# A change to a kernel

A Trainium2 kernel in raw Bass. Each change is traced through the code before it is run; then its result is given, and at the end why.

## The inputs

From the reference program:

~~~python
kernel_name = 'mk_recurrent_d2_jaxref_r8_12aa4e'
~~~

The reference program's inputs, by name, type and shape:

~~~text
L0_attn_x: float32 [1, 2048, 128]
L0_attn_Wq: float32 [128, 128]
L0_attn_bq: float32 [128]
L0_attn_Wk: float32 [128, 32]
L0_attn_bk: float32 [32]
L0_attn_Wv: float32 [128, 32]
L0_attn_bv: float32 [32]
L0_attn_ln_g: float32 [128]
L0_attn_ln_b: float32 [128]
L0_attn_Wo: float32 [128, 128]
L0_attn_bo: float32 [128]
L0_ffn_gate_W: float32 [128, 8]
L0_ffn_W1: float32 [8, 128, 64]
L0_ffn_b1: float32 [8, 64]
L0_ffn_W2: float32 [8, 64, 128]
L0_ffn_b2: float32 [8, 128]
L0_ffn_Ws1: float32 [128, 64]
L0_ffn_bs1: float32 [64]
L0_ffn_Ws2: float32 [64, 128]
L0_ffn_bs2: float32 [128]
L0_ffn_route_scale: float32 []
L1_attn_Wq: float32 [128, 128]
L1_attn_bq: float32 [128]
L1_attn_Wk: float32 [128, 128]
L1_attn_bk: float32 [128]
L1_attn_Wv: float32 [128, 128]
L1_attn_bv: float32 [128]
L1_attn_Wo: float32 [128, 128]
L1_attn_bo: float32 [128]
L1_ffn_router_w: float32 [64, 128]
L1_ffn_w_gate: float32 [64, 128, 96]
L1_ffn_w_up: float32 [64, 128, 96]
L1_ffn_w_down: float32 [64, 96, 128]
L1_ffn_ws_gate_up: float32 [128, 192]
L1_ffn_ws_down: float32 [96, 128]
~~~

## The kernel

This version passes the check below. Parts that the changes do not touch are left out, as marked.

~~~python
import numpy as np
import concourse.bass as bass
from concourse import mybir
from contextlib import ExitStack
FP32 = mybir.dt.float32
BF16 = mybir.dt.bfloat16
I32 = mybir.dt.int32
U32 = mybir.dt.uint32
ALU = mybir.AluOpType
ACT = mybir.ActivationFunctionType
AX = mybir.AxisListType
P = 128
T = 2048
D = 128
NT = T // P
CH = 512
NC = T // CH
TPC = CH // P
H = 16
HD = D // H
KV0 = 4
NG = 4
HPG = H // NG
VW = HD + 1
E0, F0 = 8, 64
# ... lines 26 to 31 stand in the diff
NU = H * NC * MP
V2 = VW * VW
LN_EPS = 1e-5
MASKED = -1e30
YAT_TOP = 1.1
YAT_A = 2.1 * 2.1
YAT_B = 2 * 2.1 - YAT_TOP
IN_SHAPES = {
    "x": (T, D), "Wq0": (D, D), "bq0": (1, D), "Wk0": (D, KV0 * HD), "bk0": (1, KV0 * HD),
# ... lines 41 to 47 left out
def two_layers(nc, ins, out, scratch, lin):
    ctx = ExitStack()
    with ctx:
        def sb(name, shape, dt=FP32):
            return ctx.enter_context(nc.sbuf_tensor(name, shape, dt))
        def sem(name):
            return ctx.enter_context(nc.semaphore(name))
        bank = [ctx.enter_context(nc.psum_tensor(f"bank{i}", [P, CH], FP32)) for i in range(4)]
        pair_bank = [ctx.enter_context(nc.psum_tensor(f"pair_bank{i}", [P, 2, CH], FP32)) for i in range(2)]
        X = sb("X", [P, NT, D])
        XN = sb("XN", [P, NT, D])
        XNT = sb("XNT", [P, T])
        QFT = sb("QFT", [P, H // 2, T], BF16)
        KFT = sb("KFT", [P, H // 2, T], BF16)
        Q32 = sb("Q32", [P, NT, D])
        K32 = sb("K32", [P, NT, D])
        VA = sb("VA", [P, NT, H * VW + 32 - VW])
        WORK = sb("WORK", [P, 2, HPG * 2 * CH])
        SG = sb("SG", [P, NT, D])
        AO = Q32
        ident = sb("ident", [P, P])
# ... lines 69 to 75 stand in the diff
        st = sb("st", [P, NT, 6])
        mv = sb("mv", [P, NT, 2])
        nrm = sb("nrm", [P, 4, NT * H * 2])
        OT = nrm[:, 0:2, :]
# ... lines 80 to 94 left out
        wsgu, wsd = sb("wsgu", [D, 2 * F1]), sb("wsd", [F1, D])
        wgu0 = sb("wgu0", [D, 2 * 2 * JB * F1])
        G32 = sb("G32", [P, H * VW])
        GC = sb("GC", [1, H * VW])
        work = WORK[:, :, :].rearrange("p a b -> p (a b)")
# ... lines 100 to 113 left out
        xn = XN[:].rearrange("p t n -> p (t n)")
        split_rest = [XN[:, 0:2 * TPC, :], XNT[:, 0:2 * CH].rearrange("p (t n) -> p t n", n=D)]
        PW = work[:, 0:NPW * UB * CH].rearrange("p (b u n) -> p b u n", b=NPW, u=UB)
        NUM = work[:, NPW * UB * CH:].rearrange("p (t h n) -> p t h n", t=NT, h=H)
        DEN = nrm[:, 3, 0:NT * H].rearrange("p (t h) -> p t h", h=H)
        TS = nrm[0:V2, 0:2, :]
        a0, a1, a2 = np.cumsum([0, 2 * CH, 2 * TPC * V2]).tolist()
        UCOPY = XNT[:, a0:a1].rearrange("p (b n) -> p b n", b=2)
        TT = XNT[:, a1:a2].rearrange("p (b n) -> p b n", b=2)
# ... lines 123 to 146 stand in the diff
        def sems(*names):
            return {n: sem(n) for n in names}
        S = sems(
# ... lines 150 to 158 stand in the diff
                "staged", "dup_staged", "featT_psum", "qfeat_evac", "kfeat_evac",
                "scores", "probs", "sums", "sums_evac", "sumsT", "ao_ready", "lnT_psum", "lnT_ready",
                "y_psum", "y_used", "x_done")}
            for i in range(2)]
        F = sems("gates_psum", "sig_ready", "gates_ready", "gateT_psum", "gateT_ready", "h_psum", "h_act",
# ... lines 164 to 170 stand in the diff
                 "matrices", "combined")
        x_rows = ins["x"].rearrange("(t p) d -> p t d", p=P)
        out_rows = out.rearrange("(t p) d -> p t d", p=P)
        scratch_rows = scratch.rearrange("(t p) n -> p t n", p=P)
        wg_v = ins["w_gate"].rearrange("d (h j f) -> d h j f", h=2, j=NJ)
        wu_v = ins["w_up"].rearrange("d (h j f) -> d h j f", h=2, j=NJ)
        wd_v = ins["w_down"].rearrange("f (h j d) -> f h j d", h=2, j=NJ)
        NJB = NJ // JB
        WEIGHTS = [
            (wqkv0[:, 0:D], ins["Wq0"]), (wqkv0[:, D:D + 32], ins["Wk0"]), (wqkv0[:, D + 32:D + 64], ins["Wv0"]),
            (bqkv0[:, 0:D], ins["bq0"]), (bqkv0[:, D:D + 32], ins["bk0"]), (bqkv0[:, D + 32:D + 64], ins["bv0"]),
            (gate_w[:], ins["gate_W"]), (rscale[:], ins["route_scale"].to_broadcast([P, 1])),
# ... lines 183 to 196 left out
        def yat_units(c):
            return [[(2 * m, 0, CH), (2 * m + 1, CH, CH)] for m in range(NT // 2)]
        UNITS = [causal_units, yat_units]
        KSTEPS = [[(n, k) for n, (c, g) in enumerate(STEPS) for k in range(len(UNITS[l](c)))] for l in range(2)]
# ... lines 201 to 206 left out
        PIECES = (("logits", 0), ("logits", 1), ("values", 0), ("values", 1), ("logits", 2), ("values", 2),
                  ("logits", 3), ("values", 3))
        NPC = len(PIECES)
# ... lines 210 to 216 stand in the diff
        block = ctx.enter_context(nc.Block())
        @block.sync
        def _(sp):
            for c in range(NC):
                sp.dma_start(X[:, c * TPC:(c + 1) * TPC, :], x_rows[:, c * TPC:(c + 1) * TPC, :]).then_inc(x_in[c], 16)
            for dst, src in WEIGHTS:
                sp.dma_start(dst, src).then_inc(S["weights_in"], 16)
            sp.wait_ge(L[1]["xn_ready"], NC)
            sp.dma_start(scratch_rows[:, :, 0:D], XN[:, :, :]).then_inc(S["moe_rows_out"], 16)
            sp.wait_ge(R["route_ready"], 1)
            sp.dma_start(scratch_rows[:, :, D:D + E1], EX).then_inc(S["moe_rows_out"], 16)
            for b in range(NJB):
                if b >= len(wgu):
                    sp.wait_ge(R["gu_psum"], b - len(wgu) + 1)
                for h in range(2):
                    sp.dma_start(wgu[b % len(wgu)][:, 0, h], wg_v[:, h, b * JB:(b + 1) * JB, :]).then_inc(gu_in[b % len(wgu)], 16)
                    sp.dma_start(wgu[b % len(wgu)][:, 1, h], wu_v[:, h, b * JB:(b + 1) * JB, :]).then_inc(gu_in[b % len(wgu)], 16)
                if b >= len(wdn):
                    sp.wait_ge(R["y_psum"], b - len(wdn) + 1)
                for h in range(2):
                    sp.dma_start(wdn[b % len(wdn)][:, h], wd_v[:, h, b * JB:(b + 1) * JB, :]).then_inc(dn_in[b % len(wdn)], 16)
            sp.wait_ge(N1["g_ready"], 1)
            for h in range(H):
                sp.dma_start(lin[h:h + 1, 0:HD * VW].rearrange("a (i j) -> (a i) j", j=VW),
                             G32[h * HD:(h + 1) * HD, h * VW:(h + 1) * VW]).then_inc(S["linear_out"], 16)
            sp.dma_start(lin[:, HD * VW:V2].rearrange("h (a j) -> a h j", a=1), GC[:].rearrange("p (h j) -> p h j", j=VW)).then_inc(S["linear_out"], 16)
            sp.wait_ge(S["linear_out"], 16 * (H + 1))
            sp.wait_ge(R["onehot"], NT)
            sp.dma_start(LROW, lin.rearrange("(a h) n -> a h n", a=1).to_broadcast([P, H, V2])).then_inc(S["linear_in"], 16)
            for c in range(NC):
                sp.wait_ge(L[1]["x_done"], c + 1)
                sp.dma_start(out_rows[:, c * TPC:(c + 1) * TPC, :], X[:, c * TPC:(c + 1) * TPC, :]).then_inc(S["out_stored"], 16)
            sp.wait_ge(S["out_stored"], 16 * NC)
        @block.gpsimd
        def _(pool):
            n_pool = [0]
            def step(ins_):
                n_pool[0] += 1
                ins_.then_inc(S["pool_step"], 1)
                pool.wait_ge(S["pool_step"], n_pool[0])
            pool.memset(ident[:], 0.0)
# ... lines 258 to 261 left out
            pool.memset(ones_col[:], 1.0)
            pool.memset(gsel[:], 0.0)
            pool.memset(gateT, 0.0)
# ... lines 265 to 271 stand in the diff
                                   pattern=[[-1, P]], channel_multiplier=1)
            pool.affine_select(out=mask_qk[:], in_=mask_qk[:], compare_op=ALU.is_ge, fill=MASKED, base=0,
# ... lines 274 to 290 stand in the diff
                if l == 0:
                    for b in range(2):
                        last = pool.memset(KF[:, b, :, 0:nk * 64].rearrange("p t (h n) -> p t h n", n=64)[:, :, :, 0:2], 1.0)
                else:
# ... lines 295 to 297 left out
                    for _ in range(3):
                        bits = np.frombuffer(np.float32(rest).tobytes(), np.uint32)[0]
                        part = np.frombuffer(np.uint32(bits & 0xFFFF0000).tobytes(), np.float32)[0]
                        parts.append(float(part))
# ... lines 302 to 305 left out
            def duplicates(l):
                nk = H if l else KV0
                for c in range(NC):
                    pool.wait_ge(L[l]["staged"], c + 1)
                    q = QF[:, c % 2].rearrange("p t (h n) -> p (t h) n", n=64)
                    if l == 0:
                        pool.tensor_copy(q[:, :, 16:24], q[:, :, 8:16])
                        pool.tensor_copy(q[:, :, 32:40], q[:, :, 8:16])
                    pool.tensor_copy(q[:, :, 48:56], q[:, :, 24:32])
                    k = KF[:, c % 2, :, 0:nk * 64].rearrange("p t (h n) -> p t h n", n=64)
                    pool.tensor_copy(k[:, :, :, 24:32], k[:, :, :, 8:16])
                    pool.tensor_copy(k[:, :, :, 40:48], k[:, :, :, 8:16])
                    pool.tensor_copy(k[:, :, :, 48:56], k[:, :, :, 16:24]).then_inc(L[l]["dup_staged"], 1)
            init_stage(0)
            duplicates(0)
# ... lines 321 to 333 stand in the diff
            def pair_matrices(h):
                if h >= 1:
                    pool.wait_ge(Y["matrices"], h)
                if h >= 2:
                    pool.wait_ge(Y["sums"], NC * MP * (h - 1))
                V3 = VA[:, :, h * VW:(h + 1) * VW].rearrange("p (m b) j -> p m b j", b=2)
                K3 = K32[:, :, h * HD:(h + 1) * HD].rearrange("p (m b) i -> p m b i", b=2)
                m_ = MM[:, h % 2].rearrange("p m (i j) -> p m i j", j=VW)
                t_ = MT.rearrange("p m (i j) -> p m i j", j=VW)
                for b, dst in ((0, m_), (1, t_)):
                    pool.tensor_tensor(dst[:, :, 0:HD, :], V3[:, :, b, :].unsqueeze(2).to_broadcast([P, MP, HD, VW]),
                                       K3[:, :, 1 - b, :].unsqueeze(3).to_broadcast([P, MP, HD, VW]), ALU.mult)
                    last = pool.tensor_scalar(dst[:, :, HD, :], V3[:, :, b, :], YAT_TOP, None, ALU.mult)
                step(last)
                pool.tensor_tensor(MM[:, h % 2], MM[:, h % 2], MT, ALU.add).then_inc(Y["matrices"], 1)
            def combine(i):
# ... lines 350 to 362 left out
                pool.tensor_tensor(DEN[:, ts, h], t_[:, :, 0, HD], t_[:, :, HD, HD], ALU.add).then_inc(Y["combined"], 1)
# ... lines 364 to 370 left out
        def _(act):
            def norm(l):
                act.wait_ge(L[l]["var_ready"], 1)
                act.activation(nrm[:, 1, 0:NT], nrm[:, 0, 0:NT], ACT.Sqrt).then_inc(L[l]["std_ready"], 1)
                for c in range(NC):
                    act.wait_ge(L[l]["xnT_psum"], c + 1)
                    act.copy(XNT[:, c * CH:(c + 1) * CH], bank[c % 2][:]).then_inc(L[l]["xnT_ready"], 1)
            def evacuate_qkv(l, scale, nk, tiles, src_of, done):
                for t in tiles:
                    src = src_of(t)
# ... lines 381 to 383 left out
                    act.copy(VA[:, t, 0:nk * VW].rearrange("p (h n) -> p h n", n=VW)[:, :, 0:HD],
                             src[:, D + nk * HD:D + 2 * nk * HD].rearrange("p (h n) -> p h n", n=HD)).then_inc(L[l][done], 1)
            def evacuate_features(l, c):
                for t in range(c * TPC, (c + 1) * TPC):
                    act.wait_ge(L[l]["featT_psum"], t + 1)
                    src = pair_bank[t % 2][:, 0, :].bitcast(BF16).rearrange("p (a n) -> p a n", n=P)
                    act.copy(QFT[:, :, t * P:(t + 1) * P], src).then_inc(L[l]["qfeat_evac"], 1)
            def duplicates(c):
                act.wait_ge(L[1]["staged"], c + 1)
                q = QF[:, c % 2].rearrange("p t (h n) -> p (t h) n", n=64)
                act.copy(q[:, :, 16:24], q[:, :, 8:16])
                act.copy(q[:, :, 32:40], q[:, :, 8:16]).then_inc(N1["dup_queries"], 1)
# ... lines 396 to 401 left out
            for c in range(NC):
                act.wait_ge(F["gateT_psum"], c + 1)
                act.copy(gateT[0:E0, c * CH:(c + 1) * CH], bank[c % 2][0:E0, :]).then_inc(F["gateT_ready"], 1)
            def ffn_out(c):
                i = down_step(c)
                act.wait_ge(F["h_psum"], i + 1)
                act.copy(SG[:, c * TPC:(c + 1) * TPC, :], bank[i % 2][:].rearrange("p (t n) -> p t n", n=D)).then_inc(F["h_act"], 1)
# ... lines 409 to 419 left out
            def m_rows(n):
                c, g = STEPS[n]
                act.wait_ge(M["mT_psum"], n + 1)
                src = bank[3][:, :].bitcast(BF16).rearrange("p (a n) -> p a n", n=CH)
                act.copy(QFT[0:2, 2 * g:2 * g + 2, c * CH:(c + 1) * CH], src[0:2]).then_inc(M["m_rows_a"], 1)
# ... lines 425 to 438 left out
            def end_layer(l):
                for c in range(NC):
# ... lines 441 to 444 left out
                    else:
                        act.copy(XNT[:, c * CH:(c + 1) * CH], bank[c % 2][:]).then_inc(L[l]["lnT_ready"], 1)
            act.wait_ge(L[0]["ao_ready"], len(STEPS))
            act.activation(SG[:], SG[:], ACT.Silu).then_inc(F["ffn_silu"], 1)
            act.wait_ge(L[0]["ao_ready"], len(STEPS) + 1)
            act.activation(nrm[:, 1, 0:NT], nrm[:, 0, 0:NT], ACT.Sqrt).then_inc(L[0]["std_ready"], 1)
            end_layer(0)
            norm(1)
            for b in range(2):
                act.wait_ge(R["logits_psum"], b + 1)
                act.copy(LG[:, 8 * b:8 * b + 8, :], bank[b][:].rearrange("p (t e) -> p t e", e=E1)).then_inc(R["logits_evac"], 1)
            pair_side = lambda t: pair_bank[t % 2][:, 0, :]
            evacuate_qkv(1, 1.0, H, range(0, 8), pair_side, "even_evac")
# ... lines 458 to 473 stand in the diff
                    act.wait_ge(R["sh_ready"], NC)
# ... lines 475 to 484 stand in the diff
                act.activation(SG[:, t, :], bank[t % 2][:, 0:D], ACT.Silu).then_inc(R["z_silu"], 1)
            for c in range(NC):
                evacuate_features(1, c)
                if c + 2 < NC:
                    duplicates(c + 2)
            act.preload_act_table_set("natural_log_exp_and_others")
            def evacuate_pair_sums(i):
# ... lines 492 to 494 left out
                act.copy(TS[:, i % 2, :], bank[i % 2][0:V2, :]).then_inc(Y["sums_evac"], 1)
            def evacuate_transposed(i):
# ... lines 497 to 499 left out
                act.copy(TT[:, i % 2, :], bank[2 + i % 2][:, 0:TPC * V2]).then_inc(Y["sumsT_evac"], 1)
# ... lines 501 to 518 left out
        def _(dve):
            n_dve = [0]
            def step(ins_):
                n_dve[0] += 1
                ins_.then_inc(S["dve_step"], 1)
                dve.wait_ge(S["dve_step"], n_dve[0])
# ... lines 525 to 528 left out
            def refine(n, add):
                v, s, r, y = (nrm[:, i, 0:n] for i in range(4))
                step(dve.tensor_scalar(s, s, 1e-30, None, ALU.max))
                step(dve.reciprocal(r, s))
                step(dve.tensor_tensor(y, v, r, ALU.mult))
                step(dve.tensor_tensor(y, y, s, ALU.add))
                step(dve.tensor_scalar(y, y, 0.5, add, ALU.mult, ALU.add))
                step(dve.reciprocal(y, y))
# ... lines 537 to 543 left out
            def layernorm(l, src, dst, var_sem, std_wait, done_sem):
                step(dve.tensor_scalar(nrm[:, 0, 0:NT], mv[:, :, 1], LN_EPS, None, ALU.add))
                dve.sem_inc(var_sem, 1)
# ... lines 547 to 553 left out
            def evacuate_odd(l, scale, nk):
                for t in range(1, NT, 2):
                    src = bank[1]
# ... lines 557 to 559 left out
                    dve.tensor_copy(VA[:, t, 0:nk * VW].rearrange("p (h n) -> p h n", n=VW)[:, :, 0:HD],
                                    src[:, D + nk * HD:D + 2 * nk * HD].rearrange("p (h n) -> p h n", n=HD)).then_inc(L[l]["odd_evac"], 1)
# ... lines 562 to 581 left out
            def evacuate_kfeatures(l, nk, c):
                for t in range(c * TPC, (c + 1) * TPC):
                    dve.wait_ge(L[l]["featT_psum"], t + 1)
                    src = pair_bank[t % 2][:, 1, :].bitcast(BF16)[:, 0:nk * 64].rearrange("p (a n) -> p a n", n=P)
                    if l == 0:
                        dve.tensor_copy(KFT[0:64, 0:nk:2, t * P:(t + 1) * P], src[0:64])
                        dve.tensor_copy(KFT[64:128, 1:nk:2, t * P:(t + 1) * P], src[64:128]).then_inc(L[l]["kfeat_evac"], 1)
                    else:
                        dve.tensor_copy(KFT[:, 0:nk // 2, t * P:(t + 1) * P], src).then_inc(L[l]["kfeat_evac"], 1)
# ... lines 591 to 594 left out
            dve.wait_ge(S["consts"], 1)
            evacuate_odd(0, float(HD) ** -0.5, KV0)
            dve.wait_ge(F["sig_ready"], 1)
            dve.wait_ge(S["weights_in"], ALL_WEIGHTS)
# ... lines 599 to 610 left out
            dve.tensor_tensor(gatew[:], small[:, :, 16:24],
                              nrm[:, 1, 0:NT].unsqueeze(2).to_broadcast([P, NT, E0]), ALU.mult).then_inc(F["gates_ready"], 1)
            for c in range(NC):
                for m in range(NM - 1):
# ... lines 615 to 617 left out
                    dve.tensor_tensor(HT(c, m), HT(c, m), bank[2 + i % 2][:], ALU.mult).then_inc(F["h_gated"], 1)
# ... lines 619 to 622 left out
            def maxima(n, lo, hi):
                for i in range(lo, hi):
# ... lines 625 to 629 left out
                    dve.reduce_max(MX[:, n % 2, hd * TPC + qt, kc:kc + 1], bank[u % 2][:, 0:w], AX.X).then_inc(M["max_done"], 1)
            def minus_max(n):
# ... lines 632 to 643 left out
                src = bank[3][:, :].bitcast(BF16).rearrange("p (a n) -> p a n", n=CH)
                dve.tensor_copy(QFT[64:66, 2 * g:2 * g + 2, c * CH:(c + 1) * CH], src[64:66]).then_inc(M["m_rows_b"], 1)
# ... lines 646 to 650 left out
            def normalize(l, n):
                c, g = STEPS[n]
                dve.wait_ge(L[l]["sumsT"], n + 1)
                src = bank[3][:].rearrange("p (t h n) -> p t h n", t=TPC, n=32)
# ... lines 655 to 661 left out
                dve.tensor_tensor(dst, src[:, :, :, 0:HD], den.unsqueeze(3).to_broadcast([P, TPC, HPG, HD]),
                                  ALU.mult).then_inc(L[l]["ao_ready"], 1)
# ... lines 664 to 678 left out
            def add_branches(l, stride):
                for t in range(NT):
                    dve.wait_ge(L[l]["y_psum"], t + 1)
                    dve.tensor_tensor(AO[:, t, :], bank[2 + t % 2][:, 0:D], SG[:, t, :], ALU.mult).then_inc(L[l]["y_used"], 1)
                    dve.wait_ge(L[l]["y_used"], t + 1)
                    last = dve.tensor_tensor(X[:, t, :], X[:, t, :], AO[:, t, :], ALU.add)
# ... lines 685 to 689 left out
            layernorm(0, AO, AO, L[0]["ao_ready"], 2, L[0]["ao_ready"])
            dve.wait_ge(F["ffn_silu"], 1)
            add_branches(0, 0)
            dve.wait_ge(L[0]["x_done"], NC)
# ... lines 694 to 699 stand in the diff
            step(last)
            for t in range(NT):
                last = dve.match_replace(RP[:, t, :], MX8[:, t, :], LG[:, t, :], -3e38)
            step(last)
            dve.tensor_tensor(EX, LG, MX8[:, :, 0:1].to_broadcast([P, NT, E1]), ALU.subtract).then_inc(R["shifted"], 1)
            step(dve.tensor_tensor(MK, LG, RP, ALU.not_equal))
            dve.wait_ge(R["exp_ready"], 1)
            step(dve.tensor_tensor(EX, EX, MK, ALU.mult))
            step(dve.tensor_reduce(nrm[:, 0, 0:NT], EX, axis=AX.X, op=ALU.add))
            step(dve.reciprocal(nrm[:, 1, 0:NT], nrm[:, 0, 0:NT]))
            dve.tensor_tensor(EX, EX, nrm[:, 1, 0:NT].unsqueeze(2).to_broadcast([P, NT, E1]), ALU.mult).then_inc(R["route_ready"], 1)
            dve.wait_ge(S["iota_ready"], 1)
            step(dve.tensor_scalar(IOD, iota[0:E1, :], -1.0, float(T), ALU.mult, ALU.add))
            for c in range(NC):
                dve.wait_ge(R["maskT_psum"], c + 1)
# ... lines 715 to 756 stand in the diff
                    dve.wait_ge(R["y_psum"], b - 1)
# ... lines 758 to 764 stand in the diff
                step(dve.tensor_tensor(y, y, YS[:, 0, jb, :], ALU.subtract))
# ... lines 766 to 771 stand in the diff
                if t >= 2:
                    dve.wait_ge(R["z_psum"], t - 1)
                dve.tensor_tensor(OH[:, t % 2], TOK[:].unsqueeze(2).to_broadcast([P, NJ, P]),
                                   iota[:, t * P:(t + 1) * P].unsqueeze(1).to_broadcast([P, NJ, P]),
                                   ALU.is_equal).then_inc(R["onehot"], 1)
            dve.wait_ge(R["z_psum"], NT)
            for c in range(NC):
                evacuate_kfeatures(1, H, c)
                if c + 2 < NC:
                    split_features(1, H, c + 2)
            for u in range(NU):
# ... lines 783 to 785 left out
                dve.tensor_copy(UCOPY[:, u % 2, :], pair_bank[u % 2][:, 1, :]).then_inc(Y["copied"], 1)
                dve.wait_ge(Y["copied"], u + 1)
                dve.tensor_tensor(PW[:, (u // UB) % NPW, u % UB, :], pair_bank[u % 2][:, 0, :], UCOPY[:, u % 2, :],
                                  ALU.mult).then_inc(Y["product"], 1)
# ... lines 790 to 792 left out
            dve.tensor_tensor(AO[:].rearrange("p t (h n) -> p t h n", n=HD), NUM,
                              DEN.unsqueeze(3).to_broadcast([P, NT, H, HD]), ALU.mult).then_inc(L[1]["ao_ready"], 1)
            add_branches(1, 0)
        @block.tensor
        def _(pe):
# ... lines 798 to 801 left out
            def norm(l):
                for c in range(NC):
# ... lines 804 to 806 left out
                    transpose_tiles(XN, c, bank[c % 2]).then_inc(L[l]["xnT_psum"], 1)
            def project(l, w, b, n):
                pe.wait_ge(L[l]["xnT_ready"], NC)
                for t in range(NT):
                    if t >= 2 and l == 0:
                        pe.wait_ge(L[0]["even_evac" if t % 2 == 0 else "odd_evac"], t // 2)
                    elif t >= 2:
                        pe.wait_ge(L[1]["even_evac"], t - 1)
# ... lines 815 to 817 left out
            def features(l, nk, chunk):
                for t in range(chunk * TPC, (chunk + 1) * TPC):
                    pe.wait_ge(L[l]["dup_staged"], t // TPC + 2)
                    if l == 1:
                        pe.wait_ge(N1["dup_queries"], t // TPC + 1)
# ... lines 823 to 833 left out
            pe.wait_ge(S["consts"], 1)
            norm(0)
            pe.wait_ge(S["weights_in"], ALL_WEIGHTS)
# ... lines 837 to 840 left out
            pe.wait_ge(L[0]["even_evac"], NT // 2)
# ... lines 842 to 850 left out
            def hidden(c):
                for m in range(NM):
# ... lines 853 to 857 left out
                    pe.matmul(bank[i % 2][0:rows, :], w, XNT[:, c * CH:(c + 1) * CH], start=True, stop=True).then_inc(F["h_psum"], 1)
                    if m < NM - 1:
# ... lines 860 to 862 left out
                        pe.matmul(bank[2 + j % 2][:], gsel[:, m, :], gateT[:, c * CH:(c + 1) * CH], start=True, stop=True).then_inc(F["gsel_psum"], 1)
            def down(c):
# ... lines 865 to 868 left out
                for i in range(TPC):
                    t = c * TPC + i
                    o = bank[s_ % 2][:, i * D:(i + 1) * D]
                    cols = slice(i * P, (i + 1) * P)
# ... lines 873 to 1004 left out
            for t in range(NT):
                last = pe.matmul(bank[t // 8][:, (t % 8) * E1:(t % 8 + 1) * E1], XNT[:, t * P:(t + 1) * P], router[:], start=True, stop=True)
# ... lines 1007 to 1011 left out
            for c in range(NC):
                if c >= 2:
                    pe.wait_ge(R["score_ready"], c - 1)
# ... lines 1015 to 1040 stand in the diff
                for which in range(2):
                    for i in range(JB):
# ... lines 1043 to 1049 stand in the diff
                pe.wait_ge(dn_in[b % len(wdn)], 32 * (b // len(wdn) + 1))
                if b >= 2:
                    pe.wait_ge(R["y_split"], b - 1)
                for i in range(JB):
                    for half in range(2):
                        last = pe.matmul(bank[2 + b % 2][64 * half:64 * half + 64, i * D:(i + 1) * D],
# ... lines 1056 to 1077 stand in the diff
                    pe.wait_ge(R["z_silu"], t - 1)
                o = bank[t % 2][:, 0:D]
                pe.matmul(o, SHH[:, t * P:(t + 1) * P], wsd[:], start=True, stop=False)
                for j in range(NJ):
                    for part in range(3):
                        last = pe.matmul(o, OH[:, t % 2, j, :], YS[:, part, j, :], start=False, stop=j == NJ - 1 and part == 2)
                last.then_inc(R["z_psum"], 1)
            pe.wait_ge(R["z_silu"], NT)
            for c in range(NC):
                features(1, H, c)
# ... lines 1088 to 1129 left out
def kernel(**inputs):
# ... lines 1131 to 1162 left out
    scratch = nc.dram_tensor("token_rows", (T, D + E1), FP32, kind="Internal").ap()
    lin = nc.dram_tensor("linear_part", (H, V2), FP32, kind="Internal").ap()
# ... lines 1165 to 1167 left out
~~~

## The check

Each version is built for the chip and then run in the instruction-level simulator with its race detector on. The run must end, and the outputs must be finite and agree with the reference within bounds. A version can fail by a data race, a semaphore race, a deadlock, NaN or inf, wrong values, a read of memory that it has not written, or a refusal by the build. The simulator fills memory that was never written with NaN and refuses most reads of bytes that still belong to an earlier tile.

## Change 1, to the kernel above

~~~diff
--- before.py
+++ after.py
@@ -26,6 +26,9 @@
 E1, F1, TOPK, CAP = 64, 96, 8, 64
 NJ = E1 // 2
 JB = 4
+ROUNDS = CAP // 8
+EPT = P // 8
+QPR = E1 // EPT
 MP = NT // 2
 UB = 4
 NPW = 3
@@ -69,7 +72,10 @@
         identb = sb("identb", [P, P], BF16)
         mask_qk = sb("mask_qk", [P, P], BF16)
         mask_kq = sb("mask_kq", [P, P], BF16)
-        block_mask = sb("block_mask", [P, H, 1])
+        expert_row = sb("expert_row", [E1, EPT, 8])
+        expert_tile = sb("expert_tile", [E1, QPR])
+        row_expert = sb("row_expert", [P, EPT])
+        row_slot = sb("row_slot", [P, 8])
         ones = sb("ones", [1, CH])
         ones_col = sb("ones_col", [P, 1])
         iota = sb("iota", [P, T])
@@ -123,24 +129,29 @@
         MM = xn[:, 0:2 * MP * V2].rearrange("p (b m n) -> p b m n", b=2, m=MP)
         MT = xn[:, 2 * MP * V2:3 * MP * V2].rearrange("p (m n) -> p m n", m=MP)
         LROW = iota[:, 0:H * V2].rearrange("p (h n) -> p h n", h=H)
-        LG, RP, MK, EX = (work[:, (4 + i) * NT * E1:(5 + i) * NT * E1].rearrange("p (t e) -> p t e", t=NT) for i in range(4))
+        LG, RP, MK, EX = (work[:, T + i * NT * E1:T + (i + 1) * NT * E1].rearrange("p (t e) -> p t e", t=NT) for i in range(4))
         MX8 = sb("MX8", [P, NT, 8])
-        SC = work[0:E1, 0:T]
-        IOD = work[0:E1, T:2 * T]
+        SC = work[0:E1, NJ * (D + E1):NJ * (D + E1) + T]
+        IOD = work[0:E1, 0:T]
         TK = sb("TK", [E1, CAP])
         TOK = sb("TOK", [P, NJ])
         IDX = sb("IDX", [P, NJ], I32)
         WS = sb("WS", [P, NJ])
+        WT = sb("WT", [E1, CAP])
+        AR = sb("AR", [E1, 2, EPT, 8])
+        WSEL = work[:, NJ * (D + E1):NJ * (D + E1) + ROUNDS * E1].rearrange("p (r q a) -> p r q a", r=ROUNDS, q=QPR)
+        YW = XNT[:, 2 * CH:3 * CH].rearrange("p (j n) -> p j n", n=D)
+        SQ = XNT[:, 3 * CH:4 * CH]
         GX = work[:, 0:NJ * (D + E1)].rearrange("p (j n) -> p j n", j=NJ)
         XBT = KFT[:, :, :].rearrange("p a b -> p (a b)").bitcast(FP32)[:, 0:NJ * P].rearrange("p (j n) -> p j n", j=NJ)
         YS = QFT[:, :, :].rearrange("p a b -> p (a b)")[:, 0:NJ * 3 * D].rearrange("p (k j n) -> p k j n", k=3, j=NJ)
         HH = XN[:].rearrange("p t n -> p (t n)")[0:F1, :].rearrange("p (b n) -> p b n", b=4)
-        SHH = nrm[:].rearrange("p a n -> p (a n)")[0:F1, :]
+        SHH = SG[:].rearrange("p t n -> p (t n)")[0:F1, :]
         later_oh = KFT[:, :, :].rearrange("p a b -> p (a b)").bitcast(FP32)[:, NJ * P:2 * NJ * P]
         later_qft = QFT[:, :, :].rearrange("p a b -> p (a b)").bitcast(FP32)[:, NJ * 3 * D // 2:]
         NGU, NDN = 2 * 2 * JB * F1, 2 * JB * D
         wgu = [m.rearrange("p (w h j f) -> p w h j f", w=2, h=2, j=JB) for m in (
-            wgu0[:], SG[:, JB:NT, :].rearrange("p t n -> p (t n)"), later_oh[:, 0:NGU], later_oh[:, NGU:2 * NGU])]
+            wgu0[:], later_oh[:, 0:NGU], later_oh[:, NGU:2 * NGU])]
         wdn = [m[0:F1].rearrange("p (h j n) -> p h j n", h=2, j=JB) for m in (
             later_qft[:, 0:NDN], later_qft[:, NDN:2 * NDN], later_oh[:, 2 * NGU:2 * NGU + NDN])]
         OH = KFT[:, :, :].rearrange("p a b -> p (a b)")[:, NJ * P * 2:NJ * P * 4].rearrange("p (b j n) -> p b j n", b=2, j=NJ)
@@ -150,9 +161,9 @@
             "x_in", "weights_in", "consts", "iota_ready", "dve_step", "pool_step", "out_stored",
             "moe_rows_out", "linear_out", "linear_in")
         x_in = [sem(f"x_in{c}") for c in range(NC)]
-        gu_in = [sem(f"gate_up_in{c}") for c in range(4)]
+        gu_in = [sem(f"gate_up_in{c}") for c in range(3)]
         dn_in = [sem(f"down_in{c}") for c in range(3)]
-        gath = [sem(f"gath{c}") for c in range(4)]
+        gathered = [sem(f"gathered{c}") for c in range(ROUNDS)]
         L = [
             {n: sem(f"l{i}_{n}") for n in (
                 "var_ready", "std_ready", "xn_ready", "xnT_psum", "xnT_ready", "proj_psum", "even_evac", "odd_evac",
@@ -164,7 +175,7 @@
                  "gsel_psum", "h_gated", "ffn_silu")
         M = sems("max_scores", "max_done", "minus_max", "mT_psum", "m_rows_a", "m_rows_b")
         R = sems("logits_psum", "logits_evac", "shifted", "exp_ready", "route_ready", "maskT_psum", "score_ready",
-                 "slots_ready", "slotT_psum", "idx_ready", "xbT_psum", "xbT_ready", "gu_psum", "silu_ready",
+                 "slots_ready", "slotT_psum", "idx_ready", "tok_psum", "wsel_ready", "wT_psum", "wT_ready", "ws_psum", "ws_ready", "xbT_psum", "xbT_ready", "gu_psum", "silu_ready",
                  "h_ready", "y_psum", "y_split", "onehot", "sh_psum", "sh_silu", "sh_ready", "z_psum", "z_silu")
         N1 = sems("dup_queries", "qk_sq", "qk_norm", "qk_scaled", "g_psum", "g_ready")
         Y = sems("distances", "copied", "product", "logs", "inverse", "sums", "sums_evac", "sumsT", "sumsT_evac",
@@ -210,7 +221,8 @@
         def maxima_after(n, piece):
             total, pieces = len(MAXIMA[n + 1]), NPC * (len(UNITS[0](STEPS[n][0])) - 1) + 2
             return min(total, (piece + 1) * total // pieces)
-        SPLIT_AFTER = (2, 5)
+        SPLIT_AFTER = (3, 5)
+        SQUARES_AFTER, SCALE_AFTER, LINEAR_AFTER = 0, 2, 4
         hidden_step = lambda c, m: NM * c + m + max(0, c - 1)
         down_step = lambda c: NM * min(c + 2, NC) + c
         H_STEPS = down_step(NC - 1) + 1
@@ -265,7 +277,10 @@
             pool.memset(gates[:], -1e30)
             pool.memset(MF[:], 0.0)
             pool.memset(KFT[:, 0:KV0, :].rearrange("p a n -> p (a n)").bitcast(FP32), 0.0)
-            pool.memset(block_mask[:], -1.0)
+            for m in (expert_row, row_slot):
+                pool.memset(m[:], 0.0)
+            for m in (expert_tile, row_expert):
+                pool.memset(m[:], 1.0)
             step(pool.memset(VA[:], 1.0))
             for m in (ident, identb):
                 pool.affine_select(out=m[:], in_=m[:], compare_op=ALU.not_equal, fill=1.0, base=0,
@@ -274,17 +289,31 @@
                                pattern=[[-1, P]], channel_multiplier=1)
             pool.affine_select(out=mask_kq[:], in_=mask_kq[:], compare_op=ALU.is_ge, fill=MASKED, base=0,
                                pattern=[[1, P]], channel_multiplier=-1)
-            step(pool.affine_select(out=block_mask[:, :, 0], in_=block_mask[:, :, 0], compare_op=ALU.is_ge, fill=0.0,
-                                    base=0, pattern=[[-HD, H]], channel_multiplier=1))
-            pool.affine_select(out=block_mask[:, :, 0], in_=block_mask[:, :, 0], compare_op=ALU.is_ge, fill=0.0,
-                               base=HD - 1, pattern=[[HD, H]], channel_multiplier=-1)
+            for q in range(QPR):
+                if q:
+                    step(last)
+                last = pool.affine_select(out=expert_row[:], in_=expert_row[:], compare_op=ALU.not_equal, fill=1.0, base=-EPT * q,
+                                          pattern=[[-1, EPT], [0, 8]], channel_multiplier=1)
+            pool.affine_select(out=expert_tile[:], in_=expert_tile[:], compare_op=ALU.is_ge, fill=0.0, base=0,
+                               pattern=[[-EPT, QPR]], channel_multiplier=1)
+            step(pool.affine_select(out=row_expert[:], in_=row_expert[:], compare_op=ALU.is_ge, fill=0.0, base=0,
+                                    pattern=[[-8, EPT]], channel_multiplier=1))
+            pool.affine_select(out=expert_tile[:], in_=expert_tile[:], compare_op=ALU.is_ge, fill=0.0, base=EPT - 1,
+                               pattern=[[EPT, QPR]], channel_multiplier=-1)
+            pool.affine_select(out=row_expert[:], in_=row_expert[:], compare_op=ALU.is_ge, fill=0.0, base=7,
+                               pattern=[[8, EPT]], channel_multiplier=-1)
+            for a in range(EPT):
+                if a:
+                    step(last)
+                last = pool.affine_select(out=row_slot[:], in_=row_slot[:], compare_op=ALU.not_equal, fill=1.0, base=-8 * a,
+                                          pattern=[[-1, 8]], channel_multiplier=1)
             gs = gsel[0:E0].rearrange("e m (h r) -> e (m h) r", h=2)
             pool.affine_select(out=gs, in_=gs, compare_op=ALU.not_equal, fill=1.0, base=0,
                                pattern=[[-1, E0], [0, F0]], channel_multiplier=1).then_inc(S["consts"], 1)
             def init_stage(l):
                 if l == 1:
                     pool.wait_ge(R["xbT_psum"], NJB)
-                    pool.wait_ge(R["sh_ready"], 1)
+                    pool.wait_ge(R["ws_ready"], 1)
                 step(pool.memset(work, 0.0))
                 qv = QF.rearrange("p b t (h n) -> p (b t h) n", n=64)
                 nk = H if l else KV0
@@ -321,13 +350,14 @@
             pool.wait_ge(F["h_act"], H_STEPS)
             pool.iota(iota[:], pattern=[[1, T]], base=0, channel_multiplier=0,
                       allow_small_or_imprecise_dtypes=True).then_inc(S["iota_ready"], 1)
-            pool.wait_ge(R["idx_ready"], 1)
             pool.wait_ge(S["moe_rows_out"], 32)
-            for j in range(NJ):
-                pool.indirect_dma_start(
-                    out=GX[:, j, :], out_offset=None, in_=scratch[:, :],
-                    in_offset=bass.IndirectOffsetOnAxis(ap=IDX[:, j:j + 1].bitcast(U32), axis=0),
-                ).then_inc(gath[j // (NJ // 4)], 16)
+            for r in range(ROUNDS):
+                pool.wait_ge(R["idx_ready"], r + 1)
+                for j in range(r * QPR, (r + 1) * QPR):
+                    pool.indirect_dma_start(
+                        out=GX[:, j, :], out_offset=None, in_=scratch[:, :],
+                        in_offset=bass.IndirectOffsetOnAxis(ap=IDX[:, j:j + 1].bitcast(U32), axis=0),
+                    ).then_inc(gathered[r], 16)
             init_stage(1)
             duplicates(1)
             pool.wait_ge(S["linear_in"], 16)
@@ -458,16 +488,19 @@
             act.wait_ge(R["shifted"], 1)
             act.activation(EX, EX, ACT.Exp).then_inc(R["exp_ready"], 1)
             evacuate_qkv(1, 1.0, H, range(8, NT), pair_side, "even_evac")
-            act.wait_ge(N1["qk_sq"], 1)
-            act.activation(nrm[:, 1, :], nrm[:, 0, :], ACT.Sqrt).then_inc(N1["qk_norm"], 1)
-            for b in range(NJB):
-                act.wait_ge(R["xbT_psum"], b + 1)
-                act.copy(XBT[:, b * JB:(b + 1) * JB, :].rearrange("p j n -> p (j n)"), bank[b % 2][:]).then_inc(R["xbT_ready"], 1)
-            for c in range(NC):
+            def shared_silu(c):
                 act.wait_ge(R["sh_psum"], c + 1)
                 if c >= 2:
                     act.wait_ge(R["sh_ready"], c - 1)
                 act.activation(HH[:, c % 2, :], pair_bank[c % 2][0:F1, 0, :], ACT.Silu).then_inc(R["sh_silu"], 1)
+            act.wait_ge(S["moe_rows_out"], 32)
+            shared_silu(0)
+            shared_silu(1)
+            for b in range(NJB):
+                act.wait_ge(R["xbT_psum"], b + 1)
+                act.copy(XBT[:, b * JB:(b + 1) * JB, :].rearrange("p j n -> p (j n)"), bank[2 + b % 2][:]).then_inc(R["xbT_ready"], 1)
+            shared_silu(2)
+            shared_silu(3)
             for b in range(NJB):
                 act.wait_ge(R["gu_psum"], b + 1)
                 if b < 2:
@@ -475,10 +508,11 @@
                 else:
                     act.wait_ge(R["h_ready"], b - 1)
                 act.activation(HH[:, b % 2, :], pair_bank[b % 2][0:F1, 0, :], ACT.Silu).then_inc(R["silu_ready"], 1)
-                if b in SPLIT_AFTER:
-                    c = SPLIT_AFTER.index(b) - 1
-                    if c >= 0:
-                        duplicates(c)
+                if b == SQUARES_AFTER + 1:
+                    act.wait_ge(N1["qk_sq"], 1)
+                    act.activation(nrm[:, 1, :], nrm[:, 0, :], ACT.Sqrt).then_inc(N1["qk_norm"], 1)
+                if b == SPLIT_AFTER[0] + 2:
+                    duplicates(0)
             duplicates(1)
             for t in range(NT):
                 act.wait_ge(R["z_psum"], t + 1)
@@ -694,6 +728,24 @@
             for c in range(NC):
                 stats(X, 1, c)
             layernorm(1, X, XN, L[1]["var_ready"], 1, L[1]["xn_ready"])
+            n1 = NT * H
+            flat = [a[:].rearrange("p t n -> p (t n)") for a in (Q32, K32)]
+            def squares():
+                dve.wait_ge(L[1]["even_evac"], NT)
+                for i, src in enumerate(flat):
+                    for c in range(NC):
+                        at = i * n1 + c * TPC * H
+                        step(dve.tensor_tensor(SQ, src[:, c * CH:(c + 1) * CH], src[:, c * CH:(c + 1) * CH], ALU.mult))
+                        step(dve.tensor_reduce(nrm[:, 0, at:at + TPC * H], SQ.rearrange("p (a n) -> p a n", n=HD), axis=AX.X, op=ALU.add))
+                dve.sem_inc(N1["qk_sq"], 1)
+            def scale_queries_keys():
+                dve.wait_ge(N1["qk_norm"], 1)
+                refine(2 * n1, 1e-8)
+                for i, (src, sign) in enumerate(zip(flat, (1.0, -1.0))):
+                    s3 = src.rearrange("p (a n) -> p a n", n=HD)
+                    dve.scalar_tensor_tensor(s3, s3, sign, nrm[:, 3, i * n1:(i + 1) * n1].unsqueeze(2).to_broadcast([P, n1, HD]),
+                                             ALU.mult, ALU.mult).then_inc(N1["qk_scaled"], 1)
+                dve.wait_ge(N1["qk_scaled"], 2)
             dve.wait_ge(R["logits_evac"], 2)
             for t in range(NT):
                 last = dve.max(MX8[:, t, :], LG[:, t, :])
@@ -715,42 +767,37 @@
                 last = dve.tensor_tensor(SC[:, c * CH:(c + 1) * CH], bank[c % 2][0:E1, :], IOD[:, c * CH:(c + 1) * CH], ALU.mult)
                 last.then_inc(R["score_ready"], 1)
             dve.wait_ge(R["score_ready"], NC)
-            for r in range(CAP // 8):
+            def round_indices(r):
+                dve.wait_ge(R["slotT_psum"], r + 1)
+                cols = slice(r * QPR, (r + 1) * QPR)
+                step(dve.tensor_scalar(TOK[:, cols], bank[r % 2][:, 0:QPR], -1.0, float(T), ALU.mult, ALU.add))
+                dve.tensor_scalar(IDX[:, cols], TOK[:, cols], float(T - 1), None, ALU.min).then_inc(R["idx_ready"], 1)
+            for r in range(ROUNDS):
                 step(dve.max(TK[:, 8 * r:8 * r + 8], SC))
-                if r < CAP // 8 - 1:
+                dve.tensor_tensor(AR[:, r % 2], TK[:, 8 * r:8 * r + 8].unsqueeze(1).to_broadcast([E1, EPT, 8]), expert_row[:],
+                                  ALU.mult).then_inc(R["slots_ready"], 1)
+                if r < ROUNDS - 1:
                     step(dve.match_replace(SC, TK[:, 8 * r:8 * r + 8], SC, 0.0))
-            dve.sem_inc(R["slots_ready"], 1)
-            dve.wait_ge(R["slotT_psum"], 1)
-            step(dve.tensor_scalar(TOK[:], bank[0][:, 0:NJ], -1.0, float(T), ALU.mult, ALU.add))
-            dve.tensor_scalar(IDX[:], TOK[:], float(T - 1), None, ALU.min).then_inc(R["idx_ready"], 1)
-            dve.wait_ge(L[1]["even_evac"], NT)
-            dve.wait_ge(S["moe_rows_out"], 32)
-            qflat, kflat = (a[:].rearrange("p t n -> p (t n)") for a in (Q32, K32))
-            n1 = NT * H
-            for i, src in enumerate((qflat, kflat)):
-                tmp = XN[:].rearrange("p t n -> p (t n)")
-                step(dve.tensor_tensor(tmp, src, src, ALU.mult))
-                step(dve.tensor_reduce(nrm[:, 0, i * n1:(i + 1) * n1], tmp.rearrange("p (a n) -> p a n", n=HD), axis=AX.X, op=ALU.add))
-            dve.sem_inc(N1["qk_sq"], 1)
-            dve.wait_ge(N1["qk_norm"], 1)
-            refine(2 * n1, 1e-8)
-            for i, (src, sign) in enumerate(((qflat, 1.0), (kflat, -1.0))):
-                s3 = src.rearrange("p (a n) -> p a n", n=HD)
-                dve.scalar_tensor_tensor(s3, s3, sign, nrm[:, 3, i * n1:(i + 1) * n1].unsqueeze(2).to_broadcast([P, n1, HD]),
-                                         ALU.mult, ALU.mult).then_inc(N1["qk_scaled"], 1)
-            dve.wait_ge(N1["qk_scaled"], 2)
-            dve.wait_ge(N1["g_psum"], 1)
-            dve.tensor_copy(G32[:], bank[2][:, 0:H * VW])
-            dve.tensor_scalar(GC[:], bank[3][0:1, 0:H * VW], -YAT_B, None, ALU.mult).then_inc(N1["g_ready"], 1)
-            for q in range(4):
-                dve.wait_ge(gath[q], 16 * NJ // 4)
-            gx = GX.rearrange("p j n -> p (j n)")
-            dve.tensor_copy(WS[0:64, :], gx[0:64, D:NJ * (D + E1):D + E1 + 1])
-            step(dve.tensor_copy(WS[64:128, :], gx[64:128, D + NJ:NJ * (D + E1):D + E1 + 1]))
+                if r >= 1:
+                    round_indices(r - 1)
+            round_indices(ROUNDS - 1)
             for c in range(NC):
                 dve.wait_ge(R["sh_silu"], c + 1)
                 dve.tensor_tensor(SHH[:, c * CH:(c + 1) * CH], pair_bank[c % 2][0:F1, 1, :],
                                   HH[:, c % 2, :], ALU.mult).then_inc(R["sh_ready"], 1)
+            dve.wait_ge(R["tok_psum"], 1)
+            dve.tensor_scalar(TOK[:], bank[0][:, 0:NJ], -1.0, float(T), ALU.mult, ALU.add)
+            for r in range(ROUNDS):
+                dve.wait_ge(gathered[r], 16 * QPR)
+            for q in range(QPR):
+                last = dve.tensor_tensor(WSEL[:, :, q], GX[:, q:NJ:QPR, D + q * EPT:D + (q + 1) * EPT],
+                                         row_expert[:].unsqueeze(1).to_broadcast([P, ROUNDS, EPT]), ALU.mult)
+            last.then_inc(R["wsel_ready"], 1)
+            dve.wait_ge(R["wT_psum"], 1)
+            dve.tensor_copy(WT[:], bank[1][0:E1, 0:CAP]).then_inc(R["wT_ready"], 1)
+            dve.wait_ge(R["ws_psum"], 1)
+            step(dve.tensor_copy(WS[:], bank[1][:, CAP:CAP + NJ]))
+            dve.sem_inc(R["ws_ready"], 1)
             for b in range(NJB):
                 dve.wait_ge(R["silu_ready"], b + 1)
                 if b >= 2:
@@ -758,7 +805,7 @@
                 dve.tensor_tensor(HH[:, 2 + b % 2, :], pair_bank[b % 2][0:F1, 1, :], HH[:, b % 2, :], ALU.mult).then_inc(R["h_ready"], 1)
                 dve.wait_ge(R["y_psum"], b + 1)
                 jb = slice(b * JB, (b + 1) * JB)
-                y = SG[:, 0:JB, :]
+                y = YW
                 step(dve.tensor_tensor(y, bank[2 + b % 2][:].rearrange("p (j n) -> p j n", n=D),
                                        WS[:, jb].unsqueeze(2).to_broadcast([P, JB, D]), ALU.mult))
                 step(dve.tensor_copy(YS[:, 0, jb, :], y))
@@ -766,6 +813,14 @@
                 step(dve.tensor_copy(YS[:, 1, jb, :], y))
                 step(dve.tensor_tensor(YS[:, 2, jb, :], y, YS[:, 1, jb, :], ALU.subtract))
                 dve.sem_inc(R["y_split"], 1)
+                if b == SQUARES_AFTER:
+                    squares()
+                if b == SCALE_AFTER:
+                    scale_queries_keys()
+                if b == LINEAR_AFTER:
+                    dve.wait_ge(N1["g_psum"], 1)
+                    dve.tensor_copy(G32[:], bank[0][:, 0:H * VW])
+                    dve.tensor_scalar(GC[:], bank[1][0:1, 0:H * VW], -YAT_B, None, ALU.mult).then_inc(N1["g_ready"], 1)
                 if b in SPLIT_AFTER:
                     split_features(1, H, SPLIT_AFTER.index(b))
             for t in range(NT):
@@ -1015,26 +1070,58 @@
                 for i in range(TPC):
                     last = pe.transpose(bank[c % 2][0:E1, i * P:(i + 1) * P], MK[:, c * TPC + i, :], ident[:])
                 last.then_inc(R["maskT_psum"], 1)
-            pe.wait_ge(R["slots_ready"], 1)
+            def shared(c):
+                if c < 2:
+                    pe.wait_ge(L[1]["even_evac"], NT)
+                else:
+                    pe.wait_ge(R["sh_ready"], c - 1)
+                for which in range(2):
+                    last = pe.matmul(pair_bank[c % 2][0:F1, which, :], wsgu[:, which * F1:(which + 1) * F1],
+                                     XNT[:, c * CH:(c + 1) * CH], start=True, stop=True)
+                last.then_inc(R["sh_psum"], 1)
+            shared(0)
+            shared(1)
+            pe.wait_ge(R["score_ready"], NC)
+            for r in range(ROUNDS + 2):
+                if r < ROUNDS:
+                    pe.wait_ge(R["slots_ready"], r + 1)
+                    if r >= 2:
+                        pe.wait_ge(R["idx_ready"], r - 1)
+                    pe.matmul(bank[r % 2][:, 0:QPR], AR[:, r % 2].rearrange("p a s -> p (a s)"), expert_tile[:],
+                              start=True, stop=True).then_inc(R["slotT_psum"], 1)
+                b = r - 2
+                if b >= 0:
+                    pe.wait_ge(gathered[b], 16 * QPR)
+                    if b >= 2:
+                        pe.wait_ge(R["xbT_ready"], b - 1)
+                    for i in range(JB):
+                        last = pe.transpose(bank[2 + b % 2][:, i * P:(i + 1) * P], GX[:, b * JB + i, 0:D], ident[:])
+                    last.then_inc(R["xbT_psum"], 1)
+            pe.wait_ge(R["idx_ready"], ROUNDS)
             for half in range(2):
                 last = pe.matmul(bank[0][64 * half:64 * half + 64, 0:NJ], TK[:], ident[0:E1, half * NJ:(half + 1) * NJ], start=True, stop=True)
-            last.then_inc(R["slotT_psum"], 1)
-            pe.wait_ge(N1["qk_scaled"], 2)
-            for t in range(NT):
-                pe.matmul(bank[2][:, 0:H * VW], K32[:, t, :], VA[:, t, 0:H * VW], start=t == 0, stop=t == NT - 1)
-            for t in range(NT):
-                last = pe.matmul(bank[3][0:1, 0:H * VW], ones_col[:], VA[:, t, 0:H * VW], start=t == 0, stop=t == NT - 1)
-            last.then_inc(N1["g_psum"], 1)
-            pe.wait_ge(R["idx_ready"], 1)
-            for b in range(NJB):
-                pe.wait_ge(gath[b * JB // (NJ // 4)], 16 * NJ // 4)
-                if b >= 2:
-                    pe.wait_ge(R["xbT_ready"], b - 1)
-                for i in range(JB):
-                    last = pe.transpose(bank[b % 2][:, i * P:(i + 1) * P], GX[:, b * JB + i, 0:D], ident[:])
-                last.then_inc(R["xbT_psum"], 1)
+            last.then_inc(R["tok_psum"], 1)
+            shared(2)
+            shared(3)
+            pe.wait_ge(R["wsel_ready"], 1)
+            for r in range(ROUNDS):
+                last = pe.matmul(bank[1][0:E1, 8 * r:8 * r + 8], WSEL[:, r].rearrange("p q a -> p (q a)"), row_slot[:], start=True, stop=True)
+            last.then_inc(R["wT_psum"], 1)
+            pe.wait_ge(R["wT_ready"], 1)
+            for half in range(2):
+                last = pe.matmul(bank[1][64 * half:64 * half + 64, CAP:CAP + NJ], WT[:], ident[0:E1, half * NJ:(half + 1) * NJ], start=True, stop=True)
+            last.then_inc(R["ws_psum"], 1)
+            def linear_part():
+                pe.wait_ge(N1["qk_scaled"], 2)
+                for t in range(NT):
+                    pe.matmul(bank[0][:, 0:H * VW], K32[:, t, :], VA[:, t, 0:H * VW], start=t == 0, stop=t == NT - 1)
+                for t in range(NT):
+                    last = pe.matmul(bank[1][0:1, 0:H * VW], ones_col[:], VA[:, t, 0:H * VW], start=t == 0, stop=t == NT - 1)
+                last.then_inc(N1["g_psum"], 1)
+            xbt5 = XBT.rearrange("p (r q) (a s) -> p r q a s", r=ROUNDS, a=EPT)
+            expert_rows = lambda e: xbt5[:, :, e // EPT, e % EPT, :]
             def gate_up(b):
-                pe.wait_ge(R["xbT_ready"], b + 1)
+                pe.wait_ge(R["xbT_ready"], NJB)
                 pe.wait_ge(gu_in[b % len(wgu)], 64 * (b // len(wgu) + 1))
                 if b >= 2:
                     pe.wait_ge(R["h_ready"], b - 1)
@@ -1043,7 +1130,7 @@
                         for half in range(2):
                             last = pe.matmul(pair_bank[b % 2][0:F1, which, i * P + half * CAP:i * P + (half + 1) * CAP],
                                              wgu[b % len(wgu)][:, which, half, i, :],
-                                             XBT[:, b * JB + i, half * CAP:(half + 1) * CAP], start=True, stop=True)
+                                             expert_rows(half * NJ + b * JB + i), start=True, stop=True)
                 last.then_inc(R["gu_psum"], 1)
             def expert_down(b):
                 pe.wait_ge(R["h_ready"], b + 1)
@@ -1056,22 +1143,16 @@
                                          HH[:, 2 + b % 2, i * P + half * CAP:i * P + (half + 1) * CAP],
                                          wdn[b % len(wdn)][:, half, i, :], start=True, stop=True)
                 last.then_inc(R["y_psum"], 1)
-            for c in range(NC):
-                if c >= 2:
-                    pe.wait_ge(R["sh_ready"], c - 1)
-                for which in range(2):
-                    last = pe.matmul(pair_bank[c % 2][0:F1, which, :], wsgu[:, which * F1:(which + 1) * F1],
-                                     XNT[:, c * CH:(c + 1) * CH], start=True, stop=True)
-                last.then_inc(R["sh_psum"], 1)
             pe.wait_ge(R["sh_ready"], NC)
-            pe.wait_ge(N1["g_ready"], 1)
             gate_up(0)
             for b in range(NJB):
                 if b + 1 < NJB:
                     gate_up(b + 1)
                 expert_down(b)
-            pe.wait_ge(R["sh_ready"], NC)
+                if b == SCALE_AFTER + 1:
+                    linear_part()
             pe.wait_ge(R["y_split"], NJB)
+            pe.wait_ge(N1["g_ready"], 1)
             for t in range(NT):
                 pe.wait_ge(R["onehot"], t + 1)
                 if t >= 2:
~~~

### Trace

1. Hunks in diff order.
- Constants ROUNDS=8, EPT=16, QPR=4.
- `block_mask` is dropped; `expert_row`, `expert_tile`, `row_expert`, `row_slot` are added.
- In `work`, LG/RP/MK/EX, SC and IOD move; WSEL is added. WT and AR are new tensors, YW and SQ are XNT slices, SHH moves from `nrm` to SG, and `wgu` goes from 4 to 3 buffers.
- Semaphores: `gu_in` 3, `gathered` 8, and six new R names.
- `SPLIT_AFTER` changes and three other positions are added.
- Pool: new masks, the `init_stage(1)` wait, gathers per round.
- ACT: shared silu moves early, XBT copies read banks 2 and 3, the Sqrt moves.
- DVE: squares and scaling enter the expert loop, indices go by round, WSEL/WT are new, YW replaces SG.
- PE: shared, slot, transpose, weight and linear matmuls are reordered; `expert_rows` is the moving operand.

2. `work` has 2·4·2·512 = 8192 columns. GX is 0..6144, IOD 0..2048, LG 2048, RP 3072, MK 4096, EX 5120..6144, SC 6144..8192, WSEL 6144..6656. Can a round-0 gather (columns 0..768) hit live IOD? `idx_ready` follows `dve.wait_ge(R["score_ready"], NC)`, after every IOD and MK use. EX is covered by `pool.wait_ge(S["moe_rows_out"], 32)`. SC lies beyond GX, so later rounds may search it while gathers land. WSEL overwrites SC only after round 7.

3. Masks. `expert_row` fills 1 where p = 16q+a, `expert_tile` keeps 16q ≤ p ≤ 16q+15, `row_expert` keeps 8a ≤ p ≤ 8a+7, and `row_slot` fills where p = 8a+s. Are the in-place selects ordered? Each loop steps the previous one. The second `expert_tile` select follows `step(...row_expert...)`, a later Pool instruction. Per the Trainium skill's GPSIMD page, each core takes instructions in turn and completion needs all eight, so that step covers the first `expert_tile` select. Partitions also stay with their core. The first selects follow the step on the VA memset, and `consts` comes last.

4. Slot matmul. out[(a,s),q] = Σk TK[k,8r+s]·expert_row[k,a]·expert_tile[k,q] = TK[16q+a, 8r+s]. K is 64, stationary width 128, moving width 4. GX tile j = 4r+q, row 8a+s therefore holds expert 16q+a, slot 8r+s. `expert_rows(e)` selects q = e//16, a = e%16 over r and s, in slot order r·8+s, 64 elements. Its free shape is 8 by 8 against a flat 64-column output. Counts and partitions agree, and it is one SBUF pattern whose later dims step along the partition. Whether the builder demands equal rank is not visible.

5. Round handshake. r=0: DVE steps `max`, writes AR[0], raises `slots_ready` to 1; PE writes bank 0. r=1: AR[1], then `round_indices(0)` waits `slotT_psum` 1. r=2: AR[0] is rewritten; PE's read of it ended by that `slotT_psum` 1 wait. PE at r=2 waits `idx_ready` 1, so bank 0 has been read. r=7: AR[1] was freed by `round_indices(5)`, and PE waits `idx_ready` 6. Can PE stall on `gathered[r-2]` while DVE waits for PE? That gather needs `idx_ready` r-1, whose matmul PE issued two trips earlier. No cycle. Four DMAs give 64 = `16 * QPR`, and only the full count is awaited.

6. XBT. Transposes use bank 2+b%2, and `xbT_ready` b-1 frees it for b≥2. Expert outputs reuse these banks only after `gate_up` waits `xbT_ready` NJB.

7. Shared expert. `shared(0)` and `shared(1)` wait `even_evac` NT, so ACT has emptied both pair banks. HH aliases XN, still leaving by DMA; `act.wait_ge(S["moe_rows_out"], 32)` protects it. `shared(2)` waits `sh_ready` 1, which follows ACT's read of half 0 and DVE's of half 1. ACT reaches `shared_silu(2)` after eight XBT copies; these depend on gathers and PE transposes, not on the later DVE loop. DVE's c=2 wait thus resolves.

8. Does SHH in SG survive the final Silu, which writes SG tile t on all partitions? Tile t is columns 128t..128t+127, exactly the columns z matmul t reads, and ACT waits `z_psum` t+1. Later matmuls read other tiles. The old SG users, `wgu[1]` and the y scratch, are gone.

9. Weights. WSEL[p,r,q,a] takes GX[p,4r+q,D+16q+a] where p//8 = a; with `row_slot` this gives WT[16q+a,8r+s]. The two half matmuls give WS[64·half+slot, j] = WT[32·half+j, slot], the old layout. Bank 1 is free through `idx_ready` 8; `wT_ready` precedes the write to columns 64..95. TOK is rebuilt from bank 0 in the old layout after `idx_ready` 8, so IDX is finished with it. `ws_ready` follows every WSEL and GX read, which makes `pool.memset(work, 0.0)` safe.

10. XNT. YW is 1024..1536 and SQ 1536..2048, first written at b=0, after `sh_ready` NC; shared was the last PE reader. `split_rest` reaches XNT 0..1024 or XN 0..1024. Which one layer 1 takes is left out; its order pairs XNT with index 1, disjoint from YW, SQ and HH.

11. Loop trips. b=0: PE runs `gate_up(0)`, `gate_up(1)`, `expert_down(0)`; DVE does y, then squares: 4 chunks × 2 tensors, 64 sums each, filling 512 columns. ACT after silu(1) waits `qk_sq`, which DVE reaches needing only silu 1 and `y_psum` 1. b=2: DVE needs silu 3, after the Sqrt; then it scales. PE at b=3 issues `expert_down(3)` before waiting `qk_scaled`, so `y_psum` 4 is not blocked. Banks 0 and 1 then take the linear sums; DVE's TOK and WS reads precede the scaling. b=4: DVE reads them and raises `g_ready`. b=3 and b=5 split; ACT duplicates 0 after silu(5), already past what DVE needs. Last: z waits `g_ready` and `y_split` 8 before overwriting banks 0 and 1.

12. SP with three buffers: b=3 waits `gu_psum` 1, b=7 waits 5; PE asks 64·(b//3+1). `later_oh` has 4096 columns: 1536+1536+1024 fits exactly. SP reaches its `g_ready` wait only after all loads, and those waits need at most 5 blocks; PE and DVE never wait for SP's linear store inside the loop.

13. Removed names: `gath` and `block_mask` have no printed use left; left-out lines cannot be checked. Tensor growth is about 1.9 KiB and the total cannot be formed.

14. No fault was found. The riskiest new access is the Silu write to SG over SHH, closed by the matching column ranges and `z_psum` t+1. What remains is the rank of the `expert_rows` operand and unseen lines. The forecast is a pass.

Verdict before the run: it passes the check (chance of passing: 83 in 100).

### Result

The version passed the check.

## Why change 1 passed

A near version failed with a data race:

~~~text
RaceCondition: Single-core race (core 0)
WRITE(WORK) without proper synchronization with prior op READ(WORK) which is DVE instruction #1168, but this WRITE is only synchronized with DVE instructions through #1167. The current op is SDMA packets on SWDGE queue 0 (qPoolDynamic) engines 0,1,2,3,4,5,6,7,8,9,10,11,12,13,14,15 (#0 on engine 0).
Prior Instruction I-5595 : DVE Max out=[dt.float32@TK_set+16:[[64, 64], [1, 8]]] in=[dt.float32@WORK_set:[[8192, 64], [1, 2048]]]  update:S[dve_step]++1
[cut]
~~~

From that version to this one:

~~~diff
--- before.py
+++ after.py
@@ -130,8 +130,8 @@
         MT = xn[:, 2 * MP * V2:3 * MP * V2].rearrange("p (m n) -> p m n", m=MP)
         LROW = iota[:, 0:H * V2].rearrange("p (h n) -> p h n", h=H)
-        LG, RP, MK, EX = (work[:, (4 + i) * NT * E1:(5 + i) * NT * E1].rearrange("p (t e) -> p t e", t=NT) for i in range(4))
+        LG, RP, MK, EX = (work[:, T + i * NT * E1:T + (i + 1) * NT * E1].rearrange("p (t e) -> p t e", t=NT) for i in range(4))
         MX8 = sb("MX8", [P, NT, 8])
-        SC = work[0:E1, 0:T]
-        IOD = work[0:E1, T:2 * T]
+        SC = work[0:E1, NJ * (D + E1):NJ * (D + E1) + T]
+        IOD = work[0:E1, 0:T]
         TK = sb("TK", [E1, CAP])
         TOK = sb("TOK", [P, NJ])
~~~

The easiest break is between the per-round gathers and the slot search. Round r's gather fills GX columns 768r to 768r+767 as soon as `pool.wait_ge(R["idx_ready"], r + 1)` passes, while DVE still runs `dve.max` and `match_replace` on SC for later rounds. No semaphore orders a gather after those later searches.

The placement keeps this right: `SC = work[0:E1, NJ * (D + E1):NJ * (D + E1) + T]` is columns 6144 to 8191, and GX ends at 6143. IOD, LG, RP, MK and EX now lie under GX. Their last uses precede the first gather, through `dve.wait_ge(R["score_ready"], NC)` and `pool.wait_ge(S["moe_rows_out"], 32)`.

The near version had `SC = work[0:E1, 0:T]`. Its message names a DVE Max writing `TK_set+16`, which is r=2, reading 2048 columns from the start of WORK. The gather was ordered only through #1167. That fits `idx_ready` reaching 1 in `round_indices(0)`, which DVE runs just before that Max. The write is therefore likely a round-0 gather, on columns 0 to 767. The rule, that an unordered write over a read is a race, comes from the message; the overlap comes from the code.

On a chip. No chip run of this version is shown, and a pass in the simulator leaves that open.

The trace in hindsight. The forecast was right. Step 2 decided it: SC at 6144..8192 beyond GX, "so later rounds may search it while gathers land", which is what the near version lacked. Step 14 named the Silu write over SHH as the riskiest access; the near run points to the gathers instead.

Step 13: "Tensor growth is about 1.9 KiB". The new tensors take 512+16+64+32+256+1024 = 1904 bytes and `block_mask` frees 64, so the growth is 1840 bytes, about 1.8 KiB.

The pass settles, for the build and simulator, the open rank of `expert_rows`, the `split_rest` choice and the unformed space total. Step 10 rested on left-out lines; step 13's unused names were checked only in printed lines.

To carry over. When one bulk step is split into rounds that overlap the search feeding it, check that the buffer still being searched lies outside every region that an early round writes, or that a wait covers the later searches.
